# A change to a kernel

A Trainium2 kernel in raw Bass. Each change is traced through the code before it is run; then its result is given, and at the end why.

## The inputs

From the reference program:

~~~python
kernel_name = 'mk_conv_attn_hybrid_d4_conv_nhwc1024_r4_fd8e2f'
~~~

The reference program's inputs, by name, type and shape:

~~~text
x: float32 [8, 16, 16, 256]
L0_conv_w_qkv0: float32 [256, 768]
L0_conv_w_out0: float32 [256, 256]
L0_conv_w_qkv1: float32 [256, 768]
L0_conv_w_out1: float32 [256, 256]
L1_conv_qkv_w: float32 [256, 768]
L1_conv_qkv_b: float32 [768]
L1_conv_proj_w: float32 [256, 256]
L1_conv_proj_b: float32 [256]
L1_conv_rel_pos_h: float32 [111, 16]
L1_conv_rel_pos_w: float32 [55, 16]
L2_attn_wq: float32 [256, 256]
L2_attn_bq: float32 [256]
L2_attn_wk: float32 [256, 256]
L2_attn_bk: float32 [256]
L2_attn_wv: float32 [256, 256]
L2_attn_bv: float32 [256]
L2_attn_wo: float32 [256, 256]
L2_attn_bo: float32 [256]
L2_attn_gamma: float32 [256]
L2_attn_beta: float32 [256]
L2_ffn_Wg: float32 [8, 256]
L2_ffn_gate_bank: float32 [8, 256, 256]
L2_ffn_up_bank: float32 [8, 256, 256]
L2_ffn_down_bank: float32 [8, 256, 256]
L3_attn_w_attn: float32 [256, 768]
L3_attn_b_attn: float32 [768]
L3_attn_w_proj: float32 [256, 256]
L3_attn_b_proj: float32 [256]
L3_ffn_Wg: float32 [8, 256]
L3_ffn_routing_bias: float32 [8]
L3_ffn_W1: float32 [8, 682, 256]
L3_ffn_W2: float32 [8, 682, 256]
L3_ffn_W3: float32 [8, 256, 682]
L3_ffn_Ws1: float32 [682, 256]
L3_ffn_Ws2: float32 [682, 256]
L3_ffn_Ws3: float32 [256, 682]
~~~

## The kernel

This version passes the check below. Parts that the changes do not touch are left out, as marked.

~~~python
from contextlib import ExitStack
import concourse.bass as bass
import numpy as np
from concourse import mybir
F32, R32, BF16 = mybir.dt.float32, mybir.dt.float32r, mybir.dt.bfloat16
ALU = mybir.AluOpType
ACT = mybir.ActivationFunctionType
AX = mybir.AxisListType
P = 128
IMAGES, SIDE, D = 8, 16, 256
SEQ = SIDE * SIDE
TOKENS = IMAGES * SEQ
TILES = TOKENS // P
KD = D // P
HEADS, DH = 16, 16
BLOCK = 512
BLOCKS = TOKENS // BLOCK
# ... lines 18 to 22 left out
class Phase:
    def __init__(self, nc, name):
        self.nc, self.name, self.ctx, self.sems = nc, name, ExitStack(), []
    def sem(self, name):
        s = self.ctx.enter_context(self.nc.semaphore(f"{self.name}_{name}"))
        self.sems.append(s)
        return s
    def sbuf(self, name, shape, dt=F32):
        return self.ctx.enter_context(self.nc.sbuf_tensor(f"{self.name}_{name}", shape, dt))
    def __enter__(self):
        return self
    def __exit__(self, *e):
        if e[0] is None:
# ... lines 36 to 41 left out
class Chain:
    def __init__(self, eng, sem):
        self.eng, self.sem, self.n = eng, sem, 0
    def __call__(self, ins):
        self.n += 1
        ins.then_inc(self.sem, 1)
        self.eng.wait_ge(self.sem, self.n)
def split_matmuls(eng, out, lhs, rhs, n_k):
# ... lines 50 to 55 stand in the diff
    link(dve.tensor_tensor(t, r, r, ALU.mult))
    link(dve.tensor_tensor(t, t, ve, ALU.mult))
    link(dve.tensor_scalar(t, t, -0.5, 1.5, ALU.mult, ALU.add))
    link(dve.tensor_tensor(r, r, t, ALU.mult))
def normalise(nc, G, name, norm, loads=(), splits=(), rests=True, stats_there=False, eps=1e-5):
    X, U, RT, ident, ps = G["X"], G["U"], G["RT"], G["ident"], G["psum"]
    gn = norm == "group"
    with Phase(nc, name) as ph:
# ... lines 64 to 71 left out
        transposed, evacuated, stats = ph.sem("transposed"), ph.sem("evacuated"), ph.sem("stats")
        group_in, group_out, var_ready, std_ready = (ph.sem("group_in"), ph.sem("group_out"),
                                                     ph.sem("var_ready"), ph.sem("std_ready"))
        chain, normed = ph.sem("chain"), ph.sem("normed")
        w_loaded, w_hi, w_lo = ph.sem("w_loaded"), ph.sem("w_hi"), ph.sem("w_lo")
        src = X if gn else U
        mean = (lambda t: ME[:, 0, t:t + 1]) if gn else (lambda t: MV[:, t, 0:1])
        def pair(b):
            return ps[:, b % 4, :].rearrange("p (k t) -> p k t", k=KD)
        with nc.Block() as block:
            @block.sync
            def _(sp):
                with nc.allow_non_contiguous_dma("512 biases, one to a partition"):
                    for dst, src in loads:
                        sp.dma_start(dst, src).then_inc(w_loaded, 16)
                if loads:
                    sp.wait_ge(w_loaded, 16 * len(loads))
            @block.gpsimd
            def _(pool):
                for i, (raw, halves) in enumerate(splits if rests else ()):
                    pool.wait_ge(w_hi, i + 1)
                    pool.tensor_tensor(halves[:, 1], raw[:], halves[:, 0], ALU.subtract).then_inc(w_lo, 1)
# ... lines 94 to 110 left out
            def _(act):
                def evacuate():
                    for b in range(IMAGES):
                        act.wait_ge(transposed, b + 1)
                        act.activation(RT[:, :, b * SEQ:(b + 1) * SEQ], pair(b), ACT.Copy).then_inc(evacuated, 1)
                def split_weights():
                    if splits:
                        act.wait_ge(w_loaded, 16 * len(loads))
                    for raw, halves in splits:
                        act.activation(halves[:, 0], raw[:], ACT.Copy).then_inc(w_hi, 1)
# ... lines 121 to 130 left out
            def _(dve):
                link = Chain(dve, chain)
                for t in range(0 if stats_there else TILES):
                    if gn:
                        b, k = t // KD, t % KD
                        dve.wait_ge(evacuated, b + 1)
                        dve.bn_stats(ST[:, t, :], RT[:, k, b * SEQ:(b + 1) * SEQ]).then_inc(stats, 1)
                    else:
                        dve.bn_stats(ST[:, t, :], X[:, t, :]).then_inc(stats, 1)
                made = 0 if stats_there else TILES
                for t in range(TILES):
                    if not stats_there:
# ... lines 143 to 145 left out
                if gn:
# ... lines 147 to 152 left out
                    link(dve.tensor_tensor(VE[:], ME[:, 1, :], TM[:], ALU.subtract))
# ... lines 154 to 158 left out
                for t in range(TILES):
                    if gn:
                        b, k = t // KD, t % KD
                        dst = RT[:, k, b * SEQ:(b + 1) * SEQ]
                        dve.tensor_scalar(dst, dst, mean(t), RS[:, t:t + 1], ALU.subtract, ALU.mult)\
                           .then_inc(normed, 1)
                    else:
                        dve.tensor_scalar(U[:, t, :], X[:, t, :], mean(t), RS[:, t:t + 1],
                                          ALU.subtract, ALU.mult).then_inc(normed, 1)
def project(nc, G, name, jobs, scr_v=None):
    RT, QF, KF, ps = G["RT"], G["QF"], G["KF"], G["psum"]
# ... lines 170 to 179 stand in the diff
        spilled = [ph.sem(f"spilled{u}") for u in range(4)]
# ... lines 181 to 193 stand in the diff
        def v_tiles(n, h):
            _, _, vt, _, _, block = part_of(n)
            return vt[:, 4 * block + 2 * h:4 * block + 2 * h + 2, :]
        with nc.Block() as block:
            @block.sync
            def _(sp):
                for n in range(STEPS):
                    _, _, vt, scr_q, scr_k, block = part_of(n)
                    tokens = slice(block * BLOCK, (block + 1) * BLOCK)
                    for u in range(4):
                        sp.wait_ge(part3, 4 * n + u + 1)
                        dst = (scr_q, scr_k)[u // 2][:, (u % 2) * P:(u % 2 + 1) * P, tokens]
                        sp.dma_start(dst.rearrange("a p n -> p a n"), PT[:, u, :, :]).then_inc(spilled[u], 16)
                    if scr_v is not None:
                        sp.wait_ge(v_ready, 2 * n + 2)
                        dst = scr_v[tokens, :].rearrange("(t p) n -> p t n", p=P)
                        sp.dma_start(dst, vt[:, 4 * block:4 * block + 4, :]).then_inc(v_spilled, 16)
                if scr_v is not None:
                    sp.wait_ge(v_spilled, 16 * STEPS)
                for u in range(4):
                    sp.wait_ge(spilled[u], 16 * STEPS)
# ... lines 215 to 236 stand in the diff
            @block.scalar
            def _(act):
                for n in range(STEPS):
# ... lines 240 to 245 stand in the diff
                            act.activation(feat(u, n), ps[:, u, :], ACT.Copy).then_inc(f_ready, 1)
                    if not bias:
                        for h in range(2):
                            act.wait_ge(v_done, 2 * n + h + 1)
# ... lines 250 to 271 stand in the diff
                        dve.wait_ge(part2, 4 * n + u + 1)
                        dve.tensor_tensor(PT[:, u, 2, :], R1[:, u, :], PT[:, u, 1, :], ALU.subtract).then_inc(part3, 1)
                    if bias:
                        for h in range(2):
                            dve.wait_ge(v_done, 2 * n + h + 1)
                            dve.tensor_tensor(v_tiles(n, h), v_bank(h), part_of(n)[0]["bias_v"][:],
# ... lines 278 to 298 stand in the diff
    K = STACK + SHIFT if softmax else STACK
    RING = 3
    PR = 8
# ... lines 302 to 304 left out
    AT_TURN, AT_DIVIDE, AT_NORMED, AT_SPLIT, AT_OUT = (5, 7, 9, 11, (13, 14)) if softmax else (5, 6, 9, 10, (13, 13))
    TURNS = UNITS // PER_BANK
    with Phase(nc, name) as ph:
        QS = ph.sbuf("q_stack", [P, RING, HEADS, SEQ], BF16)
        KS = ph.sbuf("k_stack", [P, RING, HEADS, SEQ], BF16)
        RL = ph.sbuf("rel_stack", [P, RING, HEADS, SEQ], BF16) if rel else None
        VS = ph.sbuf("v_image", [P, 2, UNITS, 32])
        QK = ph.sbuf("staged", [STACK, 2, HEADS, SEQ], BF16) if rows else None
        VG = ph.sbuf("v_rows", [P, 2, 2, UNITS, DH]) if rows else None
# ... lines 314 to 329 stand in the diff
        per_half = 16 * 2
        def st_bank(u):
            if softmax:
# ... lines 333 to 338 left out
        def index(b, n, k=0):
            return b * n + k
        def load_stack(eng, b, which, with_rel):
            for i, pair in enumerate(PAIRS):
                r = slice(i * DH, (i + 1) * DH)
                for j in which:
                    src = (scr_q, scr_k)[j][pair[j], :, bass.ds(b * SEQ, SEQ)].rearrange("(h c) t -> c h t", c=DH)
                    dst = QK[r, j, :, :] if rows else (QS, KS)[j][r, b % RING, :, :]
                    eng.dma_start(dst, src).then_inc(S["stacked"], 16)
            if with_rel:
                for i in range(6):
                    src = scr_r[i, :, bass.ds(b * SEQ, SEQ)].rearrange("(h c) t -> c h t", c=DH)
                    eng.dma_start(RL[i * DH:(i + 1) * DH, b % RING, :, :], src).then_inc(S["stacked"], 16)
        with nc.Block() as block:
            @block.sync
            def _(sp):
                def hold(sem, value):
                    sp.wait_ge(sem, value)
                    sp.sem_inc(S["sp_steps"], 1)
                def load_v(b):
                    if not (isinstance(b, int) and b == 0):
                        hold(S["v_loaded"], b * 256)
                    for h in range(HEADS):
                        src = scr_v[bass.ds(b * SEQ, SEQ), h * DH:(h + 1) * DH].rearrange("(g s) d -> s g d", s=DH)
                        sp.dma_start(VG[(h % 8) * DH:(h % 8 + 1) * DH, b % 2, h // 8, :, :], src).then_inc(S["v_loaded"], 16)
                def stack(b):
                    hold(S["stacked"], index(b, 16 * n_stack))
# ... lines 366 to 368 left out
                def place_max(b, half):
                    hold(S["max_ready"], index(b, 2, half + 1))
                    if not (isinstance(b, int) and b == 0 and half == 0):
                        hold(S["max_placed"], index(b, 2 * per_half, half * per_half))
                    for part in range(2):
                        row = QS[STACK + part:STACK + part + 1, b % RING, half * 8:half * 8 + 8, :]
                        sp.dma_start(row, MR[:, half, part, :]).then_inc(S["max_placed"], 16)
# ... lines 376 to 408 left out
            def _(pe):
# ... lines 410 to 414 left out
                def scores_for_max(b, slot, u):
# ... lines 416 to 422 left out
                    last.then_inc(S["s_done"], 1)
                def turn_max(b, half):
                    pe.wait_ge(S["s_used"], index(b, UNITS, 8 * half + 8 + 2))
                    pe.wait_ge(S["max_ready"], index(b, 2, half))
# ... lines 427 to 429 left out
                    last.then_inc(S["max_turned"], 1)
                def scores(b, slot, u):
                    if u % PER_BANK == 0:
                        pe.wait_ge(S["probs"], index(b, TURNS, u // PER_BANK + 1))
                    if softmax and u % 8 == 0:
                        pe.wait_ge(S["max_placed"], index(b, 2 * per_half, (u // 8 + 1) * per_half))
                    for t in range(2):
                        if softmax:
                            last = pe.matmul(st_bank(u)[:, t, :], cols(KS, K, slot, u, t, P), cols(QS, K, slot, u, 0, SEQ),
                                             start=True, stop=not rel)
                            if rel:
                                last = pe.matmul(st_bank(u)[:, t, :], G["where"][0:STACK, t * P:(t + 1) * P],
                                                 cols(RL, STACK, slot, u, 0, SEQ), start=False, stop=True)
# ... lines 443 to 447 left out
                def values(b, quad, k):
                    if not rows and k % 2 == 0 or not softmax and k != 3:
                        return
                    if k == (0 if rows else 1 if softmax else 3):
                        if quad % 2 == 0:
                            pe.wait_ge(S["cr_ready"], index(b, 2, quad // 2 + 1))
                        pe.wait_ge(S["v_copied"], index(b, 4, quad + 1))
                    n = k + 1 if rows else 4
                    pe.wait_ge(S["probs"], index(b, TURNS, (4 * quad + n) // PER_BANK + ST_BANKS))
                    bank = ps[:, 4, :]
                    for t in (k // 2,) if softmax and not rows else range(2):
                        for j in range(4):
                            u = 4 * quad + (k if rows else j)
                            col = slice(32 * j, 32 * j + 32)
                            if rows:
                                pv = PB[:, u % PR, t, :].rearrange("p (a j s) -> p j a s", j=4, s=DH)[:, j]
                                out = bank[col, (u % 8) * 64:(u % 8) * 64 + 64]
                                last = pe.matmul(out, VS[:, t, u, :], pv, start=t == 0, stop=t == 1)
                            elif softmax:
                                out = bank[col, (quad % 2) * SEQ:(quad % 2 + 1) * SEQ]
                                last = pe.matmul(out, VS[:, t, u, :], PB[:, u % PR, t, :], start=t == 0, stop=t == 1)
                            else:
                                out = bank[col, (quad % 2) * SEQ + t * P:(quad % 2) * SEQ + (t + 1) * P]
                                last = pe.matmul(out, VS[:, t, u, :], PB[:, u % PR, t, 0:P], start=True, stop=True)
                    if k == 3:
                        last.then_inc(S["pv_done"], 1)
# ... lines 474 to 480 stand in the diff
                        last = pe.transpose(ps[:, 5 + t, a * P:(a + 1) * P], CR[:, a, t * P:(t + 1) * P], ident[:])
                    last.then_inc(S["c_turned"], 1)
                def turn_normed(b):
                    pe.wait_ge(S["cn_ready"], index(b, 2, 2))
                    out = ps[:, 5, :].rearrange("p (k t) -> p k t", k=KD)
                    for t in range(2):
                        for k in range(KD):
                            last = pe.transpose(out[:, k, t * P:(t + 1) * P], CN[:, t, k * P:(k + 1) * P], ident[:])
# ... lines 489 to 499 stand in the diff
                    for u in range(UNITS):
                        if softmax and ahead:
                            if u == 0:
# ... lines 503 to 509 left out
                        elif not first:
# ... lines 511 to 515 left out
                        if not first and u in (AT_TURN, AT_TURN + 1):
                            turn_context(i - 1, u - AT_TURN)
                        if not first and u == AT_NORMED:
                            turn_normed(i - 1)
                        for t in range(2):
                            if not first and u == AT_OUT[t]:
                                project_out(i - 1, t)
                stack_there(0)
                if softmax:
                    for u in range(UNITS):
                        scores_for_max(0, 0, u)
                        if u == 9:
# ... lines 528 to 534 stand in the diff
                last = IMAGES - 1
                step(last, last % RING, ahead=False)
                for k in range(4):
                    values(last, 3, k)
                turn_context(last, 0)
                turn_context(last, 1)
                turn_normed(last)
                for t in range(2):
                    project_out(last, t)
            @block.scalar
# ... lines 545 to 550 stand in the diff
                        act.wait_ge(S["c_turned"], index(b, 2, 1))
                    bank = ps[:, 4, :]
                    if rows:
                        src = bank.rearrange("p (g a s) -> p a g s", a=4, s=DH)
                        dst = CR[:, :, half * P:(half + 1) * P].rearrange("p a (g s) -> p a g s", s=DH)
                        act.activation(dst, src, ACT.Copy).then_inc(S["cr_ready"], 1)
                    elif by_columns:
                        for a in range(2):
                            src = bank[:, a * SEQ:(a + 1) * SEQ].rearrange("p (x y) -> p x y", y=SIDE)
                            dst = CR[:, 2 * half + a, :].rearrange("p (y x) -> p x y", x=SIDE)
                            last = act.activation(dst, src, ACT.Copy)
                        last.then_inc(S["cr_ready"], 1)
                    else:
                        act.activation(CR[:, 2 * half:2 * half + 2, :], bank.rearrange("p (a q) -> p a q", a=2),
                                       ACT.Copy).then_inc(S["cr_ready"], 1)
# ... lines 566 to 572 stand in the diff
                            copy_context(i - 1, 1)
                        if u == 12:
                            copy_context(i, 0)
                        if not first and u == AT_SPLIT + 1:
                            split_context(i - 1)
                        if softmax:
                            act.wait_ge(S["st_done"], index(i, UNITS, u + 1))
                            if not (first and u < PR) and u % 4 == 0:
                                act.wait_ge(S["pv_done"], index(i, 4, u // 4 - 1))
                            act.activation(PB[:, u % PR], st_bank(u), ACT.Exp, scale=0.25).then_inc(S["probs"], 1)
                if softmax:
                    act.sem_inc(S["probs"], ST_BANKS)
                step(0, first=True)
                with act.Fori(1, IMAGES) as i:
                    step(i)
                copy_context(IMAGES - 1, 1)
                split_context(IMAGES - 1)
# ... lines 590 to 606 stand in the diff
                    dve.tensor_copy(words[0].rearrange("p g (h s) -> p g h s", s=DH // 2),
                                    words[1].rearrange("p h (g s) -> p g h s", s=DH // 2)).then_inc(S["permuted"], 1)
                def maxima(b, u):
                    dve.wait_ge(S["s_done"], index(b, UNITS, u + 1))
                    dve.tensor_reduce(MX[:, u // 8, :, u % 8], s_bank(u), AX.X, ALU.max).then_inc(S["s_used"], 1)
                def split_max(b, half, first=False):
                    dve.wait_ge(S["max_turned"], index(b, 2, half + 1))
                    if not first:
                        dve.wait_ge(S["max_placed"], index(b, 2 * per_half, (half - 1) * per_half))
                    bank = ps[0:8, 7, half * SEQ:(half + 1) * SEQ]
                    dve.tensor_scalar(MR[:, half, 0, :], bank, -1.0, None, ALU.mult).then_inc(S["neg_hi"], 1)
                    dve.wait_ge(S["neg_hi"], index(b, 2, half + 1))
                    dve.scalar_tensor_tensor(MR[:, half, 1, :], bank, -1.0, MR[:, half, 0, :], ALU.mult,
                                             ALU.subtract).then_inc(S["max_ready"], 1)
                def mask(b, u):
                    dve.wait_ge(S["st_done"], index(b, TURNS, u // 2 + 1))
                    dve.tensor_tensor(PB[:, u % PR:u % PR + 2, :, 0:P], st_bank(u),
                                      masks[:].unsqueeze(1).to_broadcast([P, 2, 2, P]), ALU.mult).then_inc(S["probs"], 1)
                def normalise_context(b, t):
                    dve.wait_ge(S["c_turned"], index(b, 2, t + 2))
                    src = ps[:, 5 + t, :].rearrange("p (h e) -> p h e", e=32)
                    dst = CN[:, t, :].rearrange("p (h e) -> p h e", e=DH)
                    if softmax:
                        dve.reciprocal(IV[:, t, :], src[:, :, DH]).then_inc(S["inv_ready"], 1)
                        dve.wait_ge(S["inv_ready"], index(b, 2, t + 1))
                        dve.tensor_tensor(dst, src[:, :, 0:DH], IV[:, t, :].unsqueeze(2).to_broadcast([P, HEADS, DH]),
# ... lines 633 to 642 stand in the diff
                    dve.tensor_tensor(dst, ps[:, 6, :].rearrange("p (t n) -> p t n", t=2), dst,
                                      ALU.add).then_inc(S["x_ready"], 1)
                    if stats:
                        dve.wait_ge(S["x_ready"], b + 2)
                        for t in range(2):
                            row = G["stats"][:, bass.ds(2 * b + t, 1), :].rearrange("p o n -> p (o n)")
                            src = (U if rows else X)[:, bass.ds(2 * b + t, 1), :].rearrange("p o n -> p (o n)")
                            dve.bn_stats(row, src).then_inc(S["stats"], 1)
                def step(i, first=False, ahead=True, more=True):
                    for u in range(UNITS):
# ... lines 653 to 656 left out
                        if softmax and u == 2:
                            split_max(i, 1, first=first)
                        if not softmax:
                            if not (first and u < PR) and u % 4 == 0:
                                dve.wait_ge(S["pv_done"], index(i, 4, u // 4 - 1))
                            if u % 2 == 0:
                                mask(i, u)
                        if rows and more and u in (11, 13):
                            permute(i + 2, u // 13)
# ... lines 666 to 673 stand in the diff
                    permute(0, 0)
                    permute(0, 1)
                if softmax:
                    for u in range(UNITS):
                        maxima(0, u)
                        if u == 10:
                            split_max(0, 0, first=True)
# ... lines 681 to 687 stand in the diff
                with dve.Fori(1, IMAGES - 2) as i:
                    step(i)
                step(IMAGES - 2, more=False)
                step(IMAGES - 1, ahead=False, more=False)
# ... lines 692 to 698 stand in the diff
                def copy_v(b, quad):
                    dst = VS[:, :, 4 * quad:4 * quad + 4, 0:DH]
                    if rows:
                        if quad == 0:
                            pool.wait_ge(S["v_loaded"], index(b, 256, 256))
                        for t in range(2):
                            last = pool.tensor_copy(dst[:, t], VG[:, b % 2, t, 4 * quad:4 * quad + 4])
                    else:
                        src = vt[:, bass.ds(2 * b, 2), 4 * quad * DH:4 * (quad + 1) * DH]
                        last = pool.tensor_copy(dst, src.rearrange("p t (h e) -> p t h e", e=DH))
                    last.then_inc(S["v_copied"], 1)
                pool.memset(VS[:, :, :, DH:32], 0.0).then_inc(S["setup"], 1)
                pool.wait_ge(S["setup"], 1)
                pool.memset(VS[:, :, :, DH:DH + 1], 1.0).then_inc(S["setup"], 1)
                pool.wait_ge(S["setup"], 2)
                if softmax:
                    for r in range(RING):
                        pool.memset(KS[STACK:STACK + SHIFT, r], 1.0).then_inc(S["setup"], 1)
                        pool.wait_ge(S["setup"], 3 + r)
                for quad in range(4):
                    copy_v(0, quad)
                if bo is not None:
                    pool.wait_ge(S["w_loaded"], 32)
                    for t in range(TILES):
                        dst = (U if rows else X)[:, t, :]
                        last = pool.tensor_tensor(dst, dst, BO[:], ALU.add)
                    last.then_inc(S["biased"], 1)
# ... lines 726 to 729 left out
def relative(nc, G, name, rel_h, rel_w, scr_r):
    QF, ps = G["QF"], G["psum"]
    with Phase(nc, name) as ph:
        T = ph.sbuf("tables", [P, 2, SIDE, P])
        F = ph.sbuf("rel", [P, 2, TOKENS])
        HALF = TOKENS // 2
# ... lines 736 to 738 left out
        zeroed, done, ready = ph.sem("zeroed"), ph.sem("done"), ph.sem("ready")
        placed = [ph.sem(f"placed{axis}") for axis in range(2)]
        part1, rest1, part2, part3 = (ph.sem(s) for s in ("part1", "rest1", "part2", "part3"))
        spilled = [ph.sem(f"spilled{i}") for i in range(SLOTS)]
# ... lines 743 to 754 left out
        with nc.Block() as block:
            @block.sync
            def _(sp):
# ... lines 758 to 762 left out
                for c in range(HALVES):
                    axis, t = UNITS[c // 2]
                    sp.wait_ge(part3, c + 1)
                    dst = scr_r[3 * axis:3 * axis + 3, t * P:(t + 1) * P, c % 2 * HALF:(c % 2 + 1) * HALF]
# ... lines 767 to 782 left out
            def _(act):
                for u, (axis, t) in enumerate(UNITS):
                    if u >= 2:
                        act.wait_ge(rest1, 2 * (u - 1))
                    for g in range(4):
                        act.wait_ge(done, 4 * u + g + 1)
                        src = ps[:, 4 * (u % 2) + g, :].rearrange("p (q b o) -> p q b o", b=IMAGES, o=SIDE)
# ... lines 790 to 817 left out
def route(nc, G, name, wg, bias, n_exp, top, first_col, softmax, scr_g=None):
    RT, GW, ident, ps = G["RT"], G["GW"], G["ident"], G["psum"]
    WR, WS, XS = G["w_raw"], G["w_split"], G["x_split"]
    with Phase(nc, name) as ph:
# ... lines 822 to 831 left out
        loaded, done, ready, turned, chain, shifted, exped = (
            ph.sem(s) for s in ("loaded", "done", "ready", "turned", "chain", "shifted", "exped"))
        w_lo, x_hi, x_lo = (ph.sem(s) for s in ("w_lo", "x_hi", "x_lo"))
# ... lines 835 to 839 left out
        with nc.Block() as block:
# ... lines 841 to 882 left out
            def _(dve):
# ... lines 884 to 903 left out
                dst = GW[:, :, first_col:first_col + n_exp]
# ... lines 905 to 919 left out
def experts(nc, G, name, w, n_exp, n_h, n_rest=0, rest=0, scr_g=None, stats=False):
    X, U, RT, GW, ps = G["X"], G["U"], G["RT"], G["GW"], G["psum"]
    WR, WS, XS = G["w_raw"], G["w_split"], G["x_split"]
    W1, W3 = KD * n_h * P, n_h * D
# ... lines 924 to 948 left out
    with Phase(nc, name) as ph:
# ... lines 950 to 954 left out
        S = {n: ph.sem(n) for n in names}
# ... lines 956 to 961 left out
        with nc.Block() as block:
# ... lines 963 to 977 left out
            def _(pe):
# ... lines 979 to 1002 left out
                def expert(e, r):
                    first = isinstance(e, int) and e == 0
# ... lines 1005 to 1031 left out
            def _(dve):
# ... lines 1033 to 1043 left out
                def steps(e, n, before):
                    first = before is None
# ... lines 1046 to 1071 left out
            def _(pool):
                def steps(e, r, n, splits):
                    for m in range(tiles(e)):
                        s = slot(e, n, m)
                        pool.wait_ge(S["g_hi"], tile(e, n, m) + 1)
                        pool.tensor_tensor(GS[:, 1, s], GF[:, s], GS[:, 0, s], ALU.subtract).then_inc(S["g_lo"], 1)
                        if m == LAG - 1 and splits:
                            pool.wait_ge(S["w_hi"], e * PARTS + n + 1)
                            q = slice(n * PART, (n + 1) * PART)
                            pool.tensor_tensor(WS[:, 1 - r, 1, q], WR[:, q], WS[:, 1 - r, 0, q],
                                               ALU.subtract).then_inc(S["w_split"], 1)
# ... lines 1083 to 1086 left out
def program(nc, A, out):
    scr = {n: nc.dram_tensor(f"scr_{n}", [3, D, TOKENS], BF16, kind="Internal").ap() for n in ("q0", "k0", "q1", "k1")}
    scr["r"] = nc.dram_tensor("scr_r", [6, D, TOKENS], BF16, kind="Internal").ap()
    scr["g"] = nc.dram_tensor("scr_g", [9, TOKENS], F32, kind="Internal").ap()
    scr["v"] = nc.dram_tensor("scr_v", [TOKENS, D], F32, kind="Internal").ap()
    with ExitStack() as ctx:
        def sb(name, shape, dt=F32):
            return ctx.enter_context(nc.sbuf_tensor(name, shape, dt))
        G = {"X": sb("x_tokens", [P, TILES, D]), "U": sb("u_tokens", [P, TILES, D]), "ident": sb("ident", [P, P]),
             "group_avg": sb("group_avg", [P, P]), "mask": sb("mask", [P, 2, P]),
             "stats": sb("stats", [P, TILES, 6]), "where": sb("where", [STACK, SEQ], BF16), "before": sb("before", [P, 8, 8])}
        G["psum"] = ctx.enter_context(nc.psum_tensor("psum", [P, 8, 512], F32))
        X = G["X"]
        with Phase(nc, "load") as ph:
            where32 = ph.sbuf("where32", [STACK, SEQ])
            loaded, cast = ph.sem("loaded"), ph.sem("cast")
            with nc.Block() as block:
                @block.sync
                def _(sp):
                    sp.dma_start(X[:], A["x"].rearrange("b (t y) x c -> (y x) (b t) c", t=2)).then_inc(loaded, 16)
                    sp.dma_start(G["ident"][:], A["c_ident"]).then_inc(loaded, 16)
                    sp.dma_start(G["group_avg"][:], A["c_group"]).then_inc(loaded, 16)
                    sp.dma_start(G["mask"][:], A["c_mask"]).then_inc(loaded, 16)
                    sp.dma_start(where32[:], A["c_where"]).then_inc(loaded, 16)
                    sp.dma_start(G["before"][:], A["c_before"]).then_inc(loaded, 16)
# ... lines 1112 to 1116 left out
        def values_tensor(name):
            vs.close()
            G["v0"] = vs.enter_context(nc.sbuf_tensor(name, [P, TILES, D], F32)) if name else None
        def attention_inputs():
            part = ExitStack()
            for n in ("RT", "QF", "KF"):
                G[n] = part.enter_context(nc.sbuf_tensor(f"{n}_{nc.next_id()}", [P, KD, TOKENS], F32))
            return part
# ... lines 1125 to 1131 stand in the diff
            if bias:
# ... lines 1133 to 1159 stand in the diff
        values_tensor(None)
        def feed_forward(n, wg, bias, n_exp, top, first_col, softmax, w, hidden, stats):
            n_h, rest = divmod(hidden, P)
# ... lines 1163 to 1165 left out
            with ExitStack() as part:
                G["GW"] = part.enter_context(nc.sbuf_tensor(f"gates{n}", [P, TILES, first_col + n_exp], F32))
                G["RT"] = part.enter_context(nc.sbuf_tensor(f"x_norm{n}", [P, KD, TOKENS], F32))
                G["x_split"] = part.enter_context(nc.sbuf_tensor(f"x_split{n}", [P, 2, KD, TOKENS], R32))
                G["w_raw"] = part.enter_context(nc.sbuf_tensor(f"w_raw{n}", [P, w.shape[2]], F32))
                G["w_split"] = part.enter_context(nc.sbuf_tensor(f"w_split{n}", [P, 2, 2, w.shape[2]], R32))
                normalise(nc, G, f"n{n}", "layer", [(G["w_raw"][:], w[0])], [(G["w_raw"], G["w_split"][:, 0])],
                          rests=False)
                route(nc, G, f"g{n}", wg, bias, n_exp, top, first_col, softmax, scr_g)
                experts(nc, G, f"e{n}", w, cols, n_h, n_rest, rest, scr_g, stats=stats)
        feed_forward(4, A["L2_ffn_Wg"], None, 8, 1, 0, False, A["w_ffn2"], FFN2_HIDDEN, True)
# ... lines 1177 to 1184 stand in the diff
        feed_forward(6, A["L3_ffn_Wg"], A["L3_ffn_routing_bias"], 8, 4, 1, True, A["w_ffn3"], FFN3_HIDDEN, False)
        store(nc, G, out)
def store(nc, G, out):
    with Phase(nc, "store") as ph:
        stored = ph.sem("stored")
# ... lines 1190 to 1194 left out
def affine_norm(nc, G, name, gamma, beta, eps=1e-5):
    X, U = G["X"], G["U"]
    with Phase(nc, name) as ph:
        GB = ph.sbuf("gamma_beta", [P, 2, D])
# ... lines 1199 to 1201 left out
        loaded, chain, var_ready, std_ready, scaled, with_beta = (
            ph.sem(s) for s in ("loaded", "chain", "var_ready", "std_ready", "scaled", "with_beta"))
# ... lines 1204 to 1263 left out
    n, _, hidden = w1.shape
# ... lines 1265 to 1288 left out
~~~

## The check

Each version is built for the chip and then run in the instruction-level simulator with its race detector on. The run must end, and the outputs must be finite and agree with the reference within bounds. A version can fail by a data race, a semaphore race, a deadlock, NaN or inf, wrong values, a read of memory that it has not written, or a refusal by the build. The simulator fills memory that was never written with NaN and refuses most reads of bytes that still belong to an earlier tile. The race detector takes semaphore waits and drains, with what follows from them, as order. Queue order serves between TensorE's matmuls and transposes, except in the row-tile case below; on another engine it does not order a compute instruction's write after an earlier compute instruction's read, whatever the distance. It also counts as data races, when nothing orders them, two engines on one PSUM bank and 32-partition quadrant, reads included; two matmuls from different row tiles of one tiling mode into one bank and quadrant; and two Pool instructions in which different Q7 cores both read or both write the same 16 partitions, the cores being counted from each operand's start partition. A wait on an engine's compute instruction covers its earlier compute instructions. Most reads of SBUF or PSUM bytes last written under another tensor's name are refused, padding included.

## Change 1, to the kernel above

~~~diff
--- before.py
+++ after.py
@@ -50,6 +50,10 @@
     terms = [(k, a, b) for k in range(n_k) for a, b in ((0, 0), (0, 1), (1, 0))]
     for i, (k, a, b) in enumerate(terms):
         last = eng.matmul(out, lhs(a, k), rhs(b, k), start=i == 0, stop=i == len(terms) - 1)
+    return last
+def matmuls(eng, out, lhs, rhs, n_k):
+    for k in range(n_k):
+        last = eng.matmul(out, lhs(k), rhs(k), start=k == 0, stop=k == n_k - 1)
     return last
 def inverse_root(dve, link, root, ve, r, t):
     link(dve.reciprocal(r, root))
@@ -170,10 +174,11 @@
     with Phase(nc, name) as ph:
         bias = "bias_qk" in jobs[0][0]
         STEPS = BLOCKS * len(jobs)
-        XS = ph.sbuf("x_split", [P, 2, 2, KD, BLOCK], R32)
+        turned = any(by_columns for _, by_columns, *_ in jobs)
+        XS = ph.sbuf("x_columns", [P, 2, KD, BLOCK]) if turned else None
         PT = ph.sbuf("parts", [P, 4, 3, BLOCK], BF16)
         R1 = ph.sbuf("rest", [P, 4, BLOCK])
-        x_hi, x_lo = ph.sem("x_hi"), ph.sem("x_lo")
+        x_turned = ph.sem("x_turned")
         qk_done, f_ready, part1, rest1, part2, part3 = (
             ph.sem(s) for s in ("qk_done", "f_ready", "part1", "rest1", "part2", "part3"))
         v_done, v_ready = ph.sem("v_done"), ph.sem("v_ready")
@@ -181,13 +186,12 @@
         v_spilled = ph.sem("v_spilled")
         def part_of(n):
             return jobs[n // BLOCKS] + (n % BLOCKS,)
-        def blocks(n):
+        TURNED = BLOCKS * sum(by_columns for _, by_columns, *_ in jobs)
+        def tokens_of(n, k, t0, t1):
             _, by_columns, _, _, _, block = part_of(n)
-            if not by_columns:
-                return [(RT[:, :, block * BLOCK:(block + 1) * BLOCK], lambda a: XS[:, n % 2, a])]
-            return [(RT[:, :, b * SEQ:(b + 1) * SEQ].rearrange("p k (y x) -> p k x y", x=SIDE),
-                     lambda a, h=b % 2: XS[:, n % 2, a, :, h * SEQ:(h + 1) * SEQ].rearrange("p k (x y) -> p k x y", y=SIDE))
-                    for b in (2 * block, 2 * block + 1)]
+            if by_columns:
+                return XS[:, n % 2, k, t0:t1]
+            return RT[:, k, block * BLOCK + t0:block * BLOCK + t1]
         def feat(u, n):
             block = n % BLOCKS
             return (QF, KF)[u // 2][:, u % 2, block * BLOCK:(block + 1) * BLOCK]
@@ -215,22 +219,22 @@
             @block.tensor
             def _(pe):
                 for n in range(STEPS):
-                    s, WS = n % 2, part_of(n)[0]["split"]
-                    pe.wait_ge(x_hi, n + 1)
-                    pe.wait_ge(x_lo, n + 1)
+                    W = part_of(n)[0]["raw"]
+                    if n < TURNED:
+                        pe.wait_ge(x_turned, n + 1)
                     for u in range(4):
                         if n:
                             pe.wait_ge(f_ready, 4 * (n - 1) + u + 1)
-                        split_matmuls(pe, ps[:, u, :], lambda a, k: WS[:, a, k, u * P:(u + 1) * P],
-                                      lambda a, k: XS[:, s, a, k, :], KD).then_inc(qk_done, 1)
+                        matmuls(pe, ps[:, u, :], lambda k: W[:, k, u * P:(u + 1) * P],
+                                lambda k: tokens_of(n, k, 0, BLOCK), KD).then_inc(qk_done, 1)
                     for h in range(2):
                         if n:
                             pe.wait_ge(v_ready, 2 * (n - 1) + h + 1)
                         for j in range(2):
                             t0 = (2 * h + j) * P
-                            last = split_matmuls(pe, ps[:, 4 + h, j * D:(j + 1) * D],
-                                                 lambda a, k: XS[:, s, a, k, t0:t0 + P],
-                                                 lambda a, k: WS[:, a, k, 2 * D:3 * D], KD)
+                            last = matmuls(pe, ps[:, 4 + h, j * D:(j + 1) * D],
+                                           lambda k: tokens_of(n, k, t0, t0 + P),
+                                           lambda k: W[:, k, 2 * D:3 * D], KD)
                         last.then_inc(v_done, 1)
             def v_bank(h):
                 return ps[:, 4 + h, :].rearrange("p (t n) -> p t n", t=2)
@@ -240,6 +244,8 @@
                     W = part_of(n)[0]
                     for u in range(4):
                         act.wait_ge(qk_done, 4 * n + u + 1)
+                        if n >= BLOCKS:
+                            act.wait_ge(rest1, 4 * (n - BLOCKS) + u + 1)
                         if bias:
                             act.activation(feat(u, n), ps[:, u, :], ACT.Identity, bias=W["bias_qk"][:, u:u + 1]).then_inc(f_ready, 1)
                         else:
@@ -250,22 +256,26 @@
                             act.activation(v_tiles(n, h), v_bank(h), ACT.Copy).then_inc(v_ready, 1)
             @block.vector
             def _(dve):
-                def split_block(n):
+                def turn_block(n):
                     if n >= 2:
                         dve.wait_ge(v_done, 2 * (n - 1))
-                    for src, split in blocks(n):
-                        last = dve.tensor_copy(split(0), src)
-                    last.then_inc(x_hi, 1)
-                split_block(0)
-                split_block(1)
+                    block = part_of(n)[5]
+                    for h in range(2):
+                        b = 2 * block + h
+                        src = RT[:, :, b * SEQ:(b + 1) * SEQ].rearrange("p k (y x) -> p k x y", x=SIDE)
+                        dst = XS[:, n % 2, :, h * SEQ:(h + 1) * SEQ].rearrange("p k (x y) -> p k x y", y=SIDE)
+                        last = dve.tensor_copy(dst, src)
+                    last.then_inc(x_turned, 1)
+                for n in range(min(2, TURNED)):
+                    turn_block(n)
                 for n in range(STEPS):
                     for u in range(4):
                         dve.wait_ge(f_ready, 4 * n + u + 1)
                         if n:
                             dve.wait_ge(spilled[u], 16 * n)
                         dve.tensor_copy(PT[:, u, 0, :], feat(u, n)).then_inc(part1, 1)
-                    if n + 2 < STEPS:
-                        split_block(n + 2)
+                    if n + 2 < TURNED:
+                        turn_block(n + 2)
                     for u in range(4):
                         dve.wait_ge(rest1, 4 * n + u + 1)
                         dve.tensor_copy(PT[:, u, 1, :], R1[:, u, :]).then_inc(part2, 1)
@@ -278,21 +288,12 @@
                                               ALU.add).then_inc(v_ready, 1)
             @block.gpsimd
             def _(pool):
-                def split_block(n):
-                    pool.wait_ge(x_hi, n + 1)
-                    for src, split in blocks(n):
-                        last = pool.tensor_tensor(split(1), src, split(0), ALU.subtract)
-                    last.then_inc(x_lo, 1)
-                split_block(0)
-                split_block(1)
                 for n in range(STEPS):
                     for u in range(4):
                         pool.wait_ge(part1, 4 * n + u + 1)
                         if n:
                             pool.wait_ge(part3, 4 * (n - 1) + u + 1)
                         pool.tensor_tensor(R1[:, u, :], feat(u, n), PT[:, u, 0, :], ALU.subtract).then_inc(rest1, 1)
-                    if n + 2 < STEPS:
-                        split_block(n + 2)
 def attend(nc, G, name, kind, vt, scr_q, scr_k, wo, bo=None, scr_v=None, scr_r=None, by_columns=False, stats=False):
     X, U, ident, ps, masks = G["X"], G["U"], G["ident"], G["psum"], G["mask"]
     softmax, rel, rows = kind != "linear", kind == "rel", kind == "rows"
@@ -314,16 +315,15 @@
         PB = ph.sbuf("probs", [P, PR, 2, SEQ])
         CR = ph.sbuf("context_raw", [P, 4, SEQ])
         CN = ph.sbuf("context", [P, 2, D])
-        CT = ph.sbuf("context_t", [P, 2, KD, SEQ], R32)
+        CT = ph.sbuf("context_t", [P, KD, SEQ])
         IV = ph.sbuf("inv_sum", [P, 2, HEADS])
         MX = ph.sbuf("maxima", [P, 2, 2, 8])
         MR = ph.sbuf("max_rows", [8, 2, 2, SEQ], BF16)
         WR = ph.sbuf("wo_raw", [P, KD, D])
-        WS = ph.sbuf("wo_split", [P, 2, KD, D], R32)
         BO = ph.sbuf("bo", [P, D])
-        names = ["w_loaded", "w_hi", "w_lo", "stacked", "v_loaded", "v_copied", "s_done", "s_used", "max_turned",
+        names = ["w_loaded", "stacked", "v_loaded", "v_copied", "s_done", "s_used", "max_turned",
                  "neg_hi", "max_ready", "max_placed", "st_done", "probs", "pv_done", "cr_ready", "c_turned",
-                 "inv_ready", "cn_ready", "cn_turned", "ct_hi", "ct_lo", "out_done", "x_ready", "setup", "biased",
+                 "inv_ready", "cn_ready", "cn_turned", "ct_ready", "out_done", "x_ready", "setup", "biased",
                  "permuted", "stats", "sp_steps"]
         S = {n: ph.sem(n) for n in names}
         n_stack = 2 * len(PAIRS) + (6 if rel else 0)
@@ -474,7 +474,7 @@
                 def turn_context(b, t):
                     if t == 0:
                         pe.wait_ge(S["cr_ready"], index(b, 2, 2 + 1))
-                        pe.wait_ge(S["ct_lo"], index(b, 1, 1))
+                        pe.wait_ge(S["ct_ready"], index(b, 1, 1))
                     else:
                         pe.wait_ge(S["x_ready"], index(b, 1, 1))
                     for a in range(4):
@@ -489,11 +489,9 @@
                     last.then_inc(S["cn_turned"], 1)
                 def project_out(b, t):
                     if t == 0:
-                        pe.wait_ge(S["ct_hi"], b + 1)
-                        pe.wait_ge(S["ct_lo"], b + 1 + 1)
-                    last = split_matmuls(pe, ps[:, 6, t * D:(t + 1) * D],
-                                         lambda a, k: CT[:, a, k, t * P:(t + 1) * P],
-                                         lambda a, k: WS[:, a, k, :], KD)
+                        pe.wait_ge(S["ct_ready"], b + 1 + 1)
+                    last = matmuls(pe, ps[:, 6, t * D:(t + 1) * D], lambda k: CT[:, k, t * P:(t + 1) * P],
+                                   lambda k: WR[:, k, :], KD)
                     if t == 1:
                         last.then_inc(S["out_done"], 1)
                 def step(i, slot, first=False, ahead=True):
@@ -528,7 +526,7 @@
                             turn_max(0, 0)
                 pe.wait_ge(S["setup"], RING + 2 if softmax else 2)
                 step(0, 0, first=True)
-                pe.wait_ge(S["w_lo"], 1)
+                pe.wait_ge(S["w_loaded"], 16 * (1 + (bo is not None)))
                 with pe.Fori(0, (IMAGES - 2) // RING) as turn:
                     for j in range(1, 1 + RING):
                         step(turn * RING + j, j % RING)
@@ -545,6 +543,7 @@
             def _(act):
                 load_stack(act, 0, (1,), False)
                 act.sem_inc(S["cr_ready"], 1)
+                act.sem_inc(S["ct_ready"], 1)
                 def copy_context(b, half):
                     act.wait_ge(S["pv_done"], index(b, 4, 2 * half + 2))
                     if half == 0:
@@ -566,7 +565,7 @@
                 def split_context(b):
                     act.wait_ge(S["cn_turned"], b + 1)
                     act.wait_ge(S["out_done"], b + 1)
-                    act.activation(CT[:, 0], ps[:, 5, :].rearrange("p (k t) -> p k t", k=KD), ACT.Copy).then_inc(S["ct_hi"], 1)
+                    act.activation(CT[:], ps[:, 5, :].rearrange("p (k t) -> p k t", k=KD), ACT.Copy).then_inc(S["ct_ready"], 1)
                 def step(i, first=False):
                     for u in range(UNITS):
                         if not first and u == 4:
@@ -590,17 +589,11 @@
             @block.vector
             def _(dve):
                 dve.sem_inc(S["s_used"], 2)
-                dve.sem_inc(S["ct_lo"], 1)
                 dve.sem_inc(S["x_ready"], 1)
                 dve.sem_inc(S["c_turned"], 1)
                 dve.sem_inc(S["out_done"], 1)
                 if not softmax:
                     dve.sem_inc(S["probs"], ST_BANKS)
-                def split_weights():
-                    dve.wait_ge(S["w_loaded"], 16 * (1 + (bo is not None)))
-                    dve.tensor_copy(WS[:, 0], WR[:]).then_inc(S["w_hi"], 1)
-                    dve.wait_ge(S["w_hi"], 1)
-                    dve.tensor_tensor(WS[:, 1], WR[:], WS[:, 0], ALU.subtract).then_inc(S["w_lo"], 1)
                 def permute(b, j):
                     dve.wait_ge(S["stacked"], index(b, 16 * n_stack, 16 * n_stack))
                     words = [t.bitcast(mybir.dt.int32) for t in ((QS, KS)[j][0:STACK, b % RING], QK[:, j])]
@@ -633,10 +626,6 @@
                                           ALU.mult).then_inc(S["cn_ready"], 1)
                     else:
                         dve.tensor_copy(dst, src[:, :, 0:DH]).then_inc(S["cn_ready"], 1)
-                def split_context(b):
-                    dve.wait_ge(S["ct_hi"], b + 1)
-                    dve.tensor_tensor(CT[:, 1], ps[:, 5, :].rearrange("p (k t) -> p k t", k=KD), CT[:, 0],
-                                      ALU.subtract).then_inc(S["ct_lo"], 1)
                 def add_out(b):
                     dve.wait_ge(S["out_done"], b + 2)
                     dst = (U if rows else X)[:, bass.ds(2 * b, 2), :]
@@ -666,8 +655,6 @@
                         if not first and u == AT_DIVIDE:
                             normalise_context(i - 1, 0)
                             normalise_context(i - 1, 1)
-                        if not first and u == AT_SPLIT:
-                            split_context(i - 1)
                     if not first:
                         add_out(i - 1)
                 if rows:
@@ -681,7 +668,6 @@
                 if rows:
                     permute(1, 0)
                     permute(1, 1)
-                split_weights()
                 step(0, first=True)
                 if bo is not None:
                     dve.wait_ge(S["biased"], 1)
@@ -692,7 +678,6 @@
                 last = IMAGES - 1
                 normalise_context(last, 0)
                 normalise_context(last, 1)
-                split_context(last)
                 add_out(last)
             @block.gpsimd
             def _(pool):
@@ -1125,7 +1110,8 @@
         def projection(part, name, wqkv, bias=None):
             def sb(n, shape, dt=F32):
                 return part.enter_context(nc.sbuf_tensor(f"{name}_{n}", shape, dt))
-            raw, W, loads, col = sb("w_raw", [P, KD, 3 * D]), {"split": sb("w_split", [P, 2, KD, 3 * D], R32)}, [], 0
+            raw, W, loads, col = sb("w_raw", [P, KD, 3 * D]), {}, [], 0
+            W["raw"] = raw
             for w in wqkv:
                 loads.append((raw[:, :, col:col + w.shape[1]], w.rearrange("(k p) n -> p k n", p=P)))
                 col += w.shape[1]
@@ -1133,27 +1119,27 @@
                 W["bias_qk"], W["bias_v"] = sb("bias_qk", [P, 4]), sb("bias_v", [P, 2, D])
                 loads += [(W["bias_qk"][:, 2 * i:2 * i + 2], b.rearrange("(u p) -> p u", p=P)) for i, b in enumerate(bias[:2])]
                 loads += [(W["bias_v"][:, i, :], bias[2].partition_broadcast(P)) for i in range(2)]
-            return W, loads, [(raw, W["split"])]
+            return W, loads
         values_tensor("v0")
         with attention_inputs() as part:
-            W0, loads0, splits0 = projection(part, "p0", [A["L0_conv_w_qkv0"]])
-            W1, loads1, splits1 = projection(part, "p1", [A["L0_conv_w_qkv1"]])
-            normalise(nc, G, "n0", "group", loads0 + loads1, splits0 + splits1)
+            W0, loads0 = projection(part, "p0", [A["L0_conv_w_qkv0"]])
+            W1, loads1 = projection(part, "p1", [A["L0_conv_w_qkv1"]])
+            normalise(nc, G, "n0", "group", loads0 + loads1)
             project(nc, G, "p0", [(W0, True, G["v0"], scr["q0"], scr["k0"]), (W1, False, G["U"], scr["q1"], scr["k1"])])
         attend(nc, G, "a0", "linear", G["v0"], scr["q0"], scr["k0"], A["L0_conv_w_out0"], by_columns=True)
         attend(nc, G, "a1", "linear", G["U"], scr["q1"], scr["k1"], A["L0_conv_w_out1"])
         with attention_inputs() as part:
             b = A["L1_conv_qkv_b"]
-            W, loads, splits = projection(part, "p2", [A["L1_conv_qkv_w"]], (b[0:D], b[D:2 * D], b[2 * D:3 * D]))
-            normalise(nc, G, "n2", "group", loads, splits)
+            W, loads = projection(part, "p2", [A["L1_conv_qkv_w"]], (b[0:D], b[D:2 * D], b[2 * D:3 * D]))
+            normalise(nc, G, "n2", "group", loads)
             project(nc, G, "p2", [(W, False, G["v0"], scr["q0"], scr["k0"])])
             relative(nc, G, "r2", A["rel_h"], A["rel_w"], scr["r"])
         attend(nc, G, "a2", "rel", G["v0"], scr["q0"], scr["k0"], A["L1_conv_proj_w"], A["L1_conv_proj_b"], scr_r=scr["r"],
                stats=True)
         with attention_inputs() as part:
-            W, loads, splits = projection(part, "p3", [A["L2_attn_wq"], A["L2_attn_wk"], A["L2_attn_wv"]],
+            W, loads = projection(part, "p3", [A["L2_attn_wq"], A["L2_attn_wk"], A["L2_attn_wv"]],
                                           (A["L2_attn_bq"], A["L2_attn_bk"], A["L2_attn_bv"]))
-            normalise(nc, G, "n3", "layer", loads, splits, stats_there=True)
+            normalise(nc, G, "n3", "layer", loads, stats_there=True)
             project(nc, G, "p3", [(W, False, G["v0"], scr["q0"], scr["k0"])], scr["v"])
         attend(nc, G, "a3", "rows", G["v0"], scr["q0"], scr["k0"], A["L2_attn_wo"], A["L2_attn_bo"], scr_v=scr["v"])
         affine_norm(nc, G, "f3", A["L2_attn_gamma"], A["L2_attn_beta"])
@@ -1177,8 +1163,8 @@
         values_tensor("v5")
         with attention_inputs() as part:
             b = A["L3_attn_b_attn"]
-            W, loads, splits = projection(part, "p5", [A["L3_attn_w_attn"]], (b[0:D], b[D:2 * D], b[2 * D:3 * D]))
-            normalise(nc, G, "n5", "layer", loads, splits, stats_there=True)
+            W, loads = projection(part, "p5", [A["L3_attn_w_attn"]], (b[0:D], b[D:2 * D], b[2 * D:3 * D]))
+            normalise(nc, G, "n5", "layer", loads, stats_there=True)
             project(nc, G, "p5", [(W, False, G["v0"], scr["q0"], scr["k0"])])
         attend(nc, G, "a5", "heads", G["v0"], scr["q0"], scr["k0"], A["L3_attn_w_proj"], A["L3_attn_b_proj"])
         values_tensor(None)
~~~

### Trace

**Step 1. Hunks in order.**
- `matmuls` is added: one fp32 matmul per k, no split.
- `project` head: `x_split` (R32) becomes `x_columns` [P,2,KD,512] F32, allocated only if a job is by columns. `x_hi`/`x_lo` become `x_turned`. `tokens_of` replaces `blocks`.
- PE in `project`: `W["raw"]`, a wait on `x_turned` for n < TURNED, banks 0-3 for q/k and 4-5 for v.
- Act in `project`: new wait `rest1 >= 4*(n-BLOCKS)+u+1`.
- DVE: `turn_block` replaces `split_block`. Pool: its `split_block` and `x_hi` wait go.
- `attend`: CT is one F32 [P,KD,SEQ]; WS is gone; `ct_hi`/`ct_lo` become `ct_ready`, and `w_hi`/`w_lo` go.
- PE in `attend`: waits on `ct_ready` and `w_loaded`; WR and CT are read directly.
- Act: one `sem_inc` on `ct_ready`; `split_context` writes `CT[:]`.
- DVE: `split_weights`, `split_context` and the `ct_lo` preset go.
- `projection` returns two values; four callers and the `normalise` calls follow.

**Step 2. New operands.** `matmuls` sets `start=k == 0` and `stop=k == 1` for KD = 2. The q/k moving operand is [128,512] fp32 and the output is 512 fp32, one 2 KiB bank; the Trainium skill's TensorE page allows 128×512 for all dtypes. Both operands are F32 in SBUF, as in `values`, where VS and PB are already F32. In bank 4+h the groups j = 0 and j = 1 both set start. Does the second clear the first? It clears bits, not data, and group 0 has ended by then, so nothing is lost. `project_out` in bank 6 has the same shape: t = 0 closes before t = 1.

**Step 3. Weights in `project`.** Who writes `raw` before PE reads it? `sp.dma_start(dst, src).then_inc(w_loaded, 16)` in `normalise`, and sp ends with `sp.wait_ge(w_loaded, 16 * len(loads))` inside the block, a phase before `project`. Three slices, or one of 768 columns, fill `raw`. With `splits=()` the act and Pool loops make no trip and wait on nothing. The code at the block's exit is library code; later phases read RT from the same block in the same way.

**Step 4. XS, by hand.** For job pair p0, STEPS = 8 and TURNED = 4, and the by-column job comes first, so n = 0..3 is exactly the turned set. `part_of(n)` has five fields plus block, so `[5]` is block.
- n = 0, 1: the prologue writes slots 0 and 1, both halves and both k; `last` raises `x_turned` to 1 and 2. The wait on the second copy covers the first.
- n = 2: issued in DVE step 0, waits `v_done >= 2`. PE's q/k and v reads of slot 0 in step 0 precede that increment.
- n = 3: issued in step 1, waits `v_done >= 4`. Steps n = 2, 3 issue none, since 4 < 4 is false.

Can the DVE wait hang? PE step 0 needs only `x_turned`. In step 1 it needs `f_ready` and `v_ready` of step 0, both from act, which at that point waits only on PE. The chain runs forward. For bias jobs TURNED = 0, XS is None, and `tokens_of` takes the RT branch, so None is never indexed.

**Step 5. QF/KF reuse.** Act at n = 4, u = 0 overwrites the feature block of n = 0. Its readers are DVE (`PT[:, u, 0]` copy) and Pool (the subtraction). The removed `x_lo` used to order this. Now act waits `rest1 >= 1`, raised by Pool's reading instruction, which itself came after `part1 >= 1`, DVE's read. At n = 7, u = 3 the wait is `rest1 >= 16`, the last increment of step 3. Both readers are covered, and Pool's early steps do not depend on act's later ones.

**Step 6. R1 and PT without the Pool block.** Pool's write of R1 waits `part3 >= 4(n-1)+u+1`, which follows both DVE reads of R1. PT slots are rewritten after `spilled[u] >= 16n`, whose DMA came after `part3`; Pool's read of `PT[:, u, 0]` is covered by DVE's `rest1` wait. None of this passed through `x_hi` or `x_lo`.

**Step 7. `ct_ready` counts.** The preset is 1 and each `split_context(b)` adds 1, all from act. `turn_context(0,0)` waits for 1; `turn_context(b,0)` waits for b+1, hence split(b-1) has read bank 5. For b = 4 that is 5 = 1 + splits 0..3; for b = 7, 8 = 1 + splits 0..6. `project_out(b)` waits b+2: 2 for b = 0, 9 for b = 7. Could another increment meet such a wait? Split(b) needs `cn_turned >= b+1`, which lies behind `turn_context(b)` in PE order, so no.

**Step 8. CT, WR and banks 5, 6.** Act overwrites CT after `out_done >= b+1`: preset 1 plus projections 0..b-1, so PE's reads of the old CT have ended. WR is first read by `project_out(0)` in PE's step 1, after `w_loaded` reaches 16, or 32 with `bo`; both DMAs at full count mean landed data. `turn_normed(b)` writes bank 5 after `cn_ready >= 2b+2`, so DVE has left banks 5 and 6. Next, DVE reads bank 5 for b+1 only after `c_turned`, behind PE's `ct_ready` wait, so act and DVE never meet there.

**Step 9. What DVE's removed `ct_hi` wait ordered.** `normalise_context(b+1)` rewrites CN, which `turn_normed(b)` read on PE. Is that still closed? `add_out(b)` waits `out_done >= b+2` first, and that increment follows `turn_normed(b)` in PE order. The same wait covers IV: its DVE reader raised `cn_ready`, which PE waited for. `x_ready` still guards bank 6 against `turn_context(b+1,1)`. Bias rows are guarded by Pool's own `w_loaded >= 32` and by `biased`.

**Step 10. Deadlock in `attend`.** PE at u = 13 waits for act's split at u = 12 (softmax) or 11 (linear). PE already waited for `ct_hi` there, and act's split waits only on `cn_turned` from PE's u = 9 and on an older `out_done`. The one added PE wait, `w_loaded`, depends on DMAs alone. Their issue lies in lines left out; DVE waited for the same value before.

**Step 11. Space and names.** XS halves from 16 to 8 KiB per partition and the R32 splits disappear, so space shrinks. All callers of `projection` unpack two values. No printed line still uses `W["split"]`, `ct_hi` or `w_lo` of `attend`.

**Step 12. Weighing.** No fault was found. The riskiest new access is act's overwrite of QF/KF in job 1, closed by `act.wait_ge(rest1, 4 * (n - BLOCKS) + u + 1)`. Next comes CN reuse, closed by `add_out`'s `out_done` wait. Full fp32 products should not lose accuracy against the split ones. The forecast is a pass.

Verdict before the run: it passes the check (chance of passing: 91 in 100).

### Result

The version passed the check. It also gave the right result on a Trainium2 chip.

## Why change 1 passed

A near version failed with a data race:

~~~text
RaceCondition: Single-core race (core 0)
WRITE(QF_93) without proper synchronization with prior op READ(QF_93) which is Pool instruction #10, but this WRITE is only synchronized with Pool instructions through #9.
Prior Instruction I-902 :  PL TensorTensor wait:S[p0_part3]>=1 out=[dt.float32@p0_rest_set:[[2048, 128], [1, 512]]] in=[dt.float32@QF_93_set+512:[[4096, 128], [1, 512]], dt.bfloat16@p0_parts_set:[[6144, 128], [1, 512]]] op=AluOpType.subtract  update:S[p0_rest1]++1
[cut]
~~~

From that version to this one:

~~~diff
--- before.py
+++ after.py
@@ -245,4 +245,6 @@
                     for u in range(4):
                         act.wait_ge(qk_done, 4 * n + u + 1)
+                        if n >= BLOCKS:
+                            act.wait_ge(rest1, 4 * (n - BLOCKS) + u + 1)
                         if bias:
                             act.activation(feat(u, n), ps[:, u, :], ACT.Identity, bias=W["bias_qk"][:, u:u + 1]).then_inc(f_ready, 1)
~~~

The easiest place to break was act's rewrite of QF/KF by the second job of `p0`. `feat` uses `n % BLOCKS`, so step 5 writes the block that Pool read in step 1. Before the change, Pool's `split_block(n + 2)` ran after the subtractions of step n, and PE waited `x_lo >= n + 1`. `qk_done` therefore carried those reads to act. The change removes that path. `x_turned` stops at 4, and its last increment is in DVE step 1, after the `rest1` waits of step 0 only.

The near version lacks just `if n >= BLOCKS: act.wait_ge(rest1, 4 * (n - BLOCKS) + u + 1)`. Its message fits the count: the Pool read waits `p0_part3 >= 1` and reads `QF_93` at offset 512, so it is n = 1, u = 0. The unprinted write is likely act's at n = 5, u = 0. Step 4's rewrites were still covered through `x_turned`.

With the line, act waits `rest1 >= 5` there, the increment of that very read; DVE's read precedes it through `part1`. The deciding rule, from the check and the message, is that a write needs a semaphore path from another engine's earlier read. The chip run gave the right result for the version with the line; the near version has no chip run shown.

The trace in hindsight. The forecast was right. Step 5 decided it: it found the reuse, named the removed `x_lo` as the old order, and closed it with the `rest1` wait, `rest1 >= 1` at n = 4, u = 0 and `rest1 >= 16` at n = 7, u = 3. Both recount correctly. Step 1 miscounts one thing, without effect on the verdict: `projection` is called five times (p0, p1, p2, p3, p5), not by four callers; it is `normalise` that has four changed calls. Step 3 rested partly on the block's exit, which is library code, and step 10 on left-out DMA issue lines. The pass settles both for the simulator, along with the direct fp32 products of step 12 on the check's inputs, and the chip run gave the right result too.

To carry over. When a change removes a block that fed a semaphore, check which buffer reuse elsewhere depended on that path, here a second job overwriting features that Pool still reads, and count the first reuse that the remaining semaphores no longer cover.
